# A change to a kernel

A Trainium2 kernel in raw Bass. Each change is traced through the code before it is run; then its result is given, and at the end why.

## The inputs

From the reference program:

~~~python
kernel_name = 'mk_adaln_ffn_d1_seqx_r4_5cbd36'
~~~

The reference program's inputs, by name, type and shape:

~~~text
x: float32 [32, 256, 256]
cond_2048: float32 [32, 512]
L0_cond_q_weight: float32 [256, 256]
L0_cond_k_weight: float32 [256, 256]
L0_cond_v_weight: float32 [256, 256]
L0_cond_w_weight: float32 [256, 256]
L0_cond_u_weight: float32 [256, 256]
L0_ffn_Wr: float32 [256, 8]
L0_ffn_W1: float32 [8, 256, 1024]
L0_ffn_W3: float32 [8, 256, 1024]
L0_ffn_W2: float32 [8, 1024, 256]
~~~

## The kernel

This version passes the check below. Parts that the changes do not touch are left out, as marked.

~~~python
from contextlib import ExitStack
import concourse.bass as bass
from concourse import mybir
ALU = mybir.AluOpType
ACT = mybir.ActivationFunctionType
AX = mybir.AxisListType
F32 = mybir.dt.float32
F32R = mybir.dt.float32r
BF16 = mybir.dt.bfloat16
I32 = mybir.dt.int32
U32 = mybir.dt.uint32
P = 128
B, S, D = 32, 256, 256
H, HD = 16, 16
NE, F, TOPK = 8, 1024, 2
T = B * S
CAP = -(-T * TOPK * 5 // (4 * NE))
C = D // P
# ... lines 19 to 21 left out
NBLK = CAP // BLK
# ... lines 23 to 53 stand in the diff
    def __init__(self, first, step=0, i=None):
        self.first, self.step, self.i = first, step, i
# ... lines 56 to 62 left out
    def value(self):
        return max(self.first, 0) if self.i is None else self.i * self.step + self.first
# ... lines 65 to 73 stand in the diff
    with ExitStack() as ctx:
# ... lines 75 to 77 left out
        def sb_attention(name, shape, dt=F32):
            return phase.enter_context(nc.sbuf_tensor(name, shape, dt))
        def pb(name):
            return ctx.enter_context(nc.psum_tensor(name, [P, 512], F32))
        def sem(name):
# ... lines 83 to 89 stand in the diff
        before = sb("before", [P, P], BF16)
# ... lines 91 to 102 left out
        wT = [sb_attention(f"wT{n}", [P, C, D]) for n in range(5)]
# ... lines 104 to 107 left out
        dcoef = [sb_attention(f"dcoef{n}", [P, C, B]) for n in range(5)]
# ... lines 109 to 114 left out
        rstd = sb_attention("rstd", [P, C])
# ... lines 116 to 123 stand in the diff
        vaug = [sb_attention(f"vaug{p}", [P, C, H, VW]) for p in (0, 1)]
        qst = [sb_attention(f"qst{p}", [P, H, S], BF16) for p in (0, 1)]
        kst = [sb_attention(f"kst{p}", [P, H, S], BF16) for p in (0, 1)]
        mx = sb_attention("mx", [P, C, H])
        nm = sb_attention("nm", [H, 3, S], BF16)
        nrest = sb_attention("nrest", [H, S])
        probs = [sb_attention(f"probs{n}", [P, C, S]) for n in range(8)]
# ... lines 131 to 133 left out
        on = sb_attention("on", [P, C, D])
        oT = sb_attention("oT", [P, C, S])
# ... lines 136 to 138 left out
        lg = sb_attention("lg", [P, C, NE])
# ... lines 140 to 167 left out
        banks = [pb(f"bank{n}") for n in range(8)]
        gen = banks[0:2]
        sc_ps = banks[2:4]
        st_ps = banks[4:6]
        o_ps = banks[6:8]
        gen3 = [g[:, :].rearrange("p (c n) -> p c n", c=C) for g in gen]
        filled = [sem(f"bank{n}_filled") for n in (0, 1)]
        drained = [sem(f"bank{n}_drained") for n in (0, 1)]
        w_in = sem("w_in")
# ... lines 177 to 182 stand in the diff
        numbers_ready = sem("numbers_ready")
# ... lines 184 to 194 left out
        q1_ready = sem("q1_ready")
        k1_ready = sem("k1_ready")
        q2_ready = sem("q2_ready")
        k2_ready = sem("k2_ready")
# ... lines 199 to 205 stand in the diff
        n2_ready = sem("n2_ready")
        n3_ready = sem("n3_ready")
        nm_in = sem("nm_in")
        t_filled = sem("t_filled")
        p_ready = sem("p_ready")
        av_done = sem("av_done")
# ... lines 212 to 251 left out
        WQ, WK, WV, WW, WU = range(5)
        block = ctx.enter_context(nc.Block())
        def at(i, j):
# ... lines 255 to 257 left out
        def pieces_at(i, j):
            if j % NBLK not in (1, 2, 3) or (isinstance(i, int) and j >= NBLK):
                return None, ()
            p, n = j // NBLK, 2 * (j % NBLK - 1)
# ... lines 262 to 276 stand in the diff
            for n, w in enumerate(weights):
                sp.dma_start(wload[n][:, :, :], w.rearrange("(c p) i -> p c i", p=P)).then_inc(w_in, 16)
            sp.dma_start(cond_sb[:, :], cond).then_inc(small_in, 16)
# ... lines 280 to 315 stand in the diff
            def load_expert(e):
                for n, src in enumerate((w1, w3)):
                    sp.dma_start(w_raw[:, n, :].rearrange("p (c f) -> p c f", c=C),
                                 src[bass.ds(e.value, 1), :, :].rearrange("e (c p) f -> p (e c) f", p=P))\
                        .then_inc(w_raw_in, 16)
                sp.dma_start(w_raw[:, 2, :].rearrange("p (c d) -> p c d", c=FC),
                             w2[bass.ds(e.value, 1), :, :].rearrange("e (c p) d -> p (e c) d", p=P))\
                    .then_inc(w_raw_in, 16)
# ... lines 324 to 348 stand in the diff
            sp.wait_ge(adds_out, NE * NBLK * JT * 16)
            sp.wait_ge(y_out, B * 16)
        @block.gpsimd
        def _(pool):
# ... lines 353 to 355 left out
            pool.affine_select(out=ident[:, :], in_=ident[:, :], compare_op=ALU.not_equal, fill=1.0, base=0,
                               pattern=[[-1, P]], channel_multiplier=1).then_inc(const_ready, 1)
# ... lines 358 to 360 left out
            pool.memset(minus_half[:, :], -0.5).then_inc(const_ready, 1)
            pool.iota(expert_no_i[:, :], pattern=[[1, NE]], base=0, channel_multiplier=0).then_inc(const_ready, 1)
            pool.iota(token_no[:, :], pattern=[[P, C]], base=0, channel_multiplier=1).then_inc(const_ready, 1)
# ... lines 364 to 366 left out
            pool.memset(empty[:, :, 0], T).then_inc(const_ready, 1)
            pool.memset(empty[:, :, 1], 0).then_inc(const_ready, 1)
# ... lines 369 to 375 stand in the diff
                pool.wait_ge(set_drained, n + 7)
                pool.tensor_tensor(dcoef[n][:, :, :], dcoef[n][:, :, :],
                                   minus_half[:, :].rearrange("p (c b) -> p c b", c=C), ALU.pow)\
                    .then_inc(roots_ready, 1)
            def scale_x(t, p):
                pool.wait_ge(x_in[p], (t * 16 + (32 - 16 * p)).value)
                pool.wait_ge(xn_ready, t.value)
                pool.tensor_tensor(xs[:, :, :], x_tok[p][:, :, :],
                                   s1_all[p][:, :].unsqueeze(1).to_broadcast([P, C, D]), ALU.mult)\
                    .then_inc(xs_ready, 1)
            def inverse_root(t):
                pool.wait_ge(var_ready, (t + 1).value)
# ... lines 388 to 405 stand in the diff
                        pool.indirect_dma_start(
                            out=slots, out_offset=bass.IndirectOffsetOnAxis(ap=slot_i[:, c, k:k + 1], axis=0),
                            in_=entry[:, c, k, :], in_offset=None, bounds_check=NE * CAP - 1, oob_is_err=False)\
                            .then_inc(entries_out, 16)
            def pro():
                for t, p in ((Count(0), 0), (Count(1), 1)):
# ... lines 412 to 429 stand in the diff
                        out=xe[b][:, j, :], out_offset=None, in_=y_rows,
                        in_offset=bass.IndirectOffsetOnAxis(ap=tab[b][:, j, 0:1].bitcast(U32), axis=0),
# ... lines 432 to 438 stand in the diff
                    pool.indirect_dma_start(
                        out=out_rows, out_offset=bass.IndirectOffsetOnAxis(ap=tab[b][:, j, 0:1].bitcast(U32), axis=0),
                        in_=ye[:, j, :], in_offset=None, bounds_check=T - 1, oob_is_err=False,
                        compute_op=ALU.add).then_inc(adds_out, 16)
            def last():
                pool.wait_ge(entries_out, B * C * TOPK * 16)
                pool.wait_ge(y_out, B * 16)
# ... lines 446 to 448 left out
                def blocks(i, more):
                    for j in range(2 * NBLK):
                        if more or j < 2 * NBLK - 1:
# ... lines 452 to 458 stand in the diff
                blocks(NE // 2 - 1, False)
            slots_of(pool, pro, slot, last)
        @block.scalar
        def _(act):
            act.wait_ge(d_ready, 3)
            def ev_xT(t, p):
                b = BANK["xT"]
                act.wait_ge(filled[b], uses("xT", t).value)
                act.activation(xT[:, :, :], gen3[b], ACT.Copy).then_inc(drained[b], 1)
            def first_part(t, p, use, n, parts, first):
# ... lines 469 to 475 stand in the diff
                act.wait_ge(parts_out, (t * 32 - (32 - 16 * n)).value)
            def ev_vT(t, p):
                b = BANK["vT"]
                act.wait_ge(filled[b], uses("vT", t).value)
                for c in range(C):
# ... lines 481 to 493 stand in the diff
                    .then_inc(o_drained, 1)
            def ev_oT(t, p):
                b = BANK["oT"]
                act.wait_ge(filled[b], uses("oT", t).value)
                act.activation(oT[:, :, :], gen3[b], ACT.Copy).then_inc(drained[b], 1)
            def ev_u(t, p):
                b = BANK["u"]
                act.wait_ge(filled[b], uses("u", t).value)
                for c in range(C):
                    ins = act.activation(skipT[:, c, :], gen3[b][:, c, :], ACT.Copy,
                                         scale=dcoef[WU][:, c, bass.ds(t.value, 1)])
                ins.then_inc(drained[b], 1)
            def ev_y(t, p):
                b = BANK["y"]
                act.wait_ge(y_out, (t * 16).value)
                act.wait_ge(filled[b], uses("y", t).value)
                act.activation(y_tok[:, :, :], gen3[b], ACT.Copy).then_inc(drained[b], 1)
            def ex_gap(t, p):
                act.wait_ge(gap_ready, (t + 1).value)
                act.wait_ge(pr_ready, t.value)
                act.activation(ex[:, :], gap[:, :], ACT.Exp).then_inc(ex_ready, 1)
            def pro():
                for t, p in ((Count(0), 0), (Count(1), 1)):
                    ev_xT(t, p)
                    parts_free(t, 1)
                    first_part(t, p, "q", WQ, qparts, q1_ready)
                    parts_free(t, 2)
                    first_part(t, p, "k", WK, kparts, k1_ready)
                    ev_vT(t, p)
            def split_high(e, p, n):
                act.wait_ge(w_raw_in, (e * 48 + 48).value)
                act.activation(piece(w_hi[p], n), piece(w_raw, n), ACT.Copy).then_inc(w_hi_ready, 1)
            def take_high(nb):
                act.wait_ge(up_filled, (nb * FC).value)
                for c in range(C):
                    act.wait_ge(xeT_filled, (nb * C + (c + 1)).value)
                    act.activation(xeT_hi[:, c, :], gen[c][:, :], ACT.Copy).then_inc(xeT_hi_ready, 1)
# ... lines 531 to 558 stand in the diff
                    nb = at(i, j)
                    for f in range(FC):
                        act.wait_ge(up_filled, (nb * FC + (f + 1)).value)
                        act.activation(sg[f % 2][:, :], banks[2 + f % 2][:, :], ACT.Silu).then_inc(sg_ready, 1)
# ... lines 563 to 582 left out
            slots_of(act, pro, slot, last)
# ... lines 584 to 591 stand in the diff
            dve.wait_ge(numbers_ready, 2)
            dve.tensor_scalar(expert_base[:, :], expert_no[:, :], float(CAP), None, ALU.mult).then_inc(d_ready, 1)
            dve.wait_ge(set_filled, 1)
            dve.tensor_copy(condT[:, :, :], banks[2][:, 0:4 * B].rearrange("p (c b) -> p c b", c=4))\
                .then_inc(set_drained, 1)
            dve.wait_ge(set_drained, 1)
# ... lines 598 to 605 stand in the diff
                dve.wait_ge(set_filled, n + 7)
                ps = banks[2 + n % 2][:, 0:C * B].rearrange("p (c b) -> p c b", c=C)
                dve.tensor_scalar(dcoef[n][:, :, :], ps, 1e-8, None, ALU.add).then_inc(set_drained, 1)
            dve.wait_ge(roots_ready, 5)
            dve.tensor_scalar(dcoef[WQ][:, :, :], dcoef[WQ][:, :, :], HD ** -0.5, None, ALU.mult).then_inc(d_ready, 1)
# ... lines 611 to 613 left out
            def norm(t, p):
                dve.wait_ge(xs_ready, (t + 1).value)
                for c in range(C):
# ... lines 617 to 623 stand in the diff
                ins.then_inc(aggr_ready, 1)
# ... lines 625 to 631 left out
            def rest(t, p, use, n, parts, rst, first, third):
                b = BANK[use]
                dve.wait_ge(first, (t + 1).value)
# ... lines 635 to 641 stand in the diff
                b = BANK["v"]
                dve.wait_ge(av_done, ((t - 1) * 4).value)
                dve.wait_ge(filled[b], uses("v", t).value)
# ... lines 645 to 655 stand in the diff
                dve.wait_ge(nm_in, (t * 48).value)
                dve.wait_ge(filled[b], uses("maxT", t).value)
                dve.tensor_scalar(nm[:, 0, :], ps, -1.0, None, ALU.mult).then_inc(n1_ready, 1)
                dve.wait_ge(n1_ready, (t + 1).value)
                dve.scalar_tensor_tensor(out=nrest[:, :], in0=ps, scalar=-1.0, in1=nm[:, 0, :],
                                         op0=ALU.mult, op1=ALU.subtract).then_inc(drained[b], 1)
                dve.wait_ge(drained[b], uses("maxT", t).value)
# ... lines 663 to 665 left out
            def normalise(t, p, c):
                use = ("o2a", "o2b")[c]
# ... lines 668 to 675 left out
            def ev_w(t, p):
                b = BANK["w"]
                dve.wait_ge(filled[b], uses("w", t).value)
                dve.wait_ge(drained[BANK["u"]], uses("u", t).value)
                for c in range(C):
                    ins = dve.scalar_tensor_tensor(out=yT[:, c, :], in0=gen3[b][:, c, :],
                                                   scalar=dcoef[WW][:, c, bass.ds(t.value, 1)], in1=skipT[:, c, :],
                                                   op0=ALU.mult, op1=ALU.add)
                ins.then_inc(drained[b], 1)
            def choose(t, p):
                b = BANK["lg"]
                dve.wait_ge(filled[b], uses("lg", t).value)
# ... lines 688 to 700 stand in the diff
                ins.then_inc(idx_ready, 1)
                dve.wait_ge(ex_ready, t.value)
                dve.tensor_tensor(gap[:, :], top8[:, :, 1], top8[:, :, 0], ALU.subtract).then_inc(gap_ready, 1)
# ... lines 704 to 713 left out
            def route(t, p):
# ... lines 715 to 753 left out
                dve.tensor_scalar(token_f[:, :], token_f[:, :], float(S), None, ALU.add).then_inc(token_read, 1)
                dve.wait_ge(token_read, (t * 2 + 2).value)
            def pro():
                for t, p in ((Count(0), 0), (Count(1), 1)):
# ... lines 758 to 787 stand in the diff
                dve.tensor_tensor(piece(w_lo[p], n), piece(w_raw, n), piece(w_hi[p], n), ALU.subtract)\
# ... lines 789 to 826 left out
                blocks(NE // 2 - 1, False)
# ... lines 828 to 834 stand in the diff
            ins.then_inc(set_filled, 1)
            pe.wait_ge(w_in, 5 * 16)
            for n in range(5):
                pe.wait_ge(set_drained, n)
# ... lines 839 to 867 left out
            def a_xT(t, p):
                b = begin("xT", t)
                pe.wait_ge(xn_ready, (t + 1).value)
                transposes(gen3[b], xn).then_inc(filled[b], 1)
            def a_proj(t, p, use, n):
                pe.wait_ge(drained[BANK["xT"]], uses("xT", t).value)
                project(begin(use, t), wT[n], xT)
            def a_v(t, p):
# ... lines 876 to 905 stand in the diff
                pe.wait_ge(p_ready, (t * H + (4 * g + 4)).value)
# ... lines 907 to 912 left out
                ins.then_inc(av_done, 1)
            def d_o2(t, p, c):
                use = ("o2a", "o2b")[c]
                b = begin(use, t)
                pe.wait_ge(o_drained, (t * 2 + 2).value)
                for g in range(4):
                    ins = pe.transpose(gen[b][:, g * P:(g + 1) * P], oTa[:, g, c * P:(c + 1) * P], ident[:, :])
                ins.then_inc(filled[b], 1)
            def d_oT(t, p):
                b = begin("oT", t)
                pe.wait_ge(drained[BANK["o2a"]], uses("o2a", t).value)
                pe.wait_ge(drained[BANK["o2b"]], uses("o2b", t).value)
                transposes(gen3[b], on).then_inc(filled[b], 1)
            def d_w(t, p):
                b = begin("w", t)
                pe.wait_ge(drained[BANK["oT"]], uses("oT", t).value)
                project(b, wT[WW], oT)
            def d_u(t, p):
                project(begin("u", t), wT[WU], vT[p])
            def d_y(t, p):
                b = begin("y", t)
                pe.wait_ge(drained[BANK["w"]], uses("w", t).value)
# ... lines 935 to 940 stand in the diff
                                        start=(k == 0), stop=(k == C - 1))
                ins.then_inc(filled[b], 1)
            def r_counts(t, p):
                b = begin("rt", t)
                pe.wait_ge(chosen_ready, (t + 1).value)
                pe.matmul(gen[b][:, 0:C * NE], before[:, :], chosen[:, :, :].rearrange("p c e -> p (c e)"),
                          start=True, stop=True)
                pe.matmul(gen[b][:, C * NE:2 * C * NE], ones[:, :], chosen[:, :, :].rearrange("p c e -> p (c e)"),
                          start=True, stop=True).then_inc(filled[b], 1)
            def pro():
                pe.wait_ge(d_ready, 3)
                for t, p in ((Count(0), 0), (Count(1), 1)):
                    a_xT(t, p)
# ... lines 954 to 990 stand in the diff
                for c in range(C):
# ... lines 992 to 1020 left out
            def blocks(i, more):
                for j in range(2 * NBLK):
# ... lines 1023 to 1027 left out
                    half = Count(i * NBLK + (j + 1) // 2) if isinstance(i, int) else Count((j + 1) // 2, NBLK, i)
# ... lines 1029 to 1056 left out
~~~

## The check

Each version is built for the chip and then run in the instruction-level simulator with its race detector on. The run must end, and the outputs must be finite and agree with the reference within bounds. A version can fail by a data race, a semaphore race, a deadlock, NaN or inf, wrong values, a read of memory that it has not written, or a refusal by the build. The simulator fills memory that was never written with NaN and refuses most reads of bytes that still belong to an earlier tile.

## Change 1, to the kernel above

~~~diff
--- before.py
+++ after.py
@@ -23,31 +23,33 @@
 PIECES = 6
 PIECE = 3 * C * F // PIECES
 assert NBLK * BLK == CAP and S == D == C * P
+CONSTANTS = 14
 CLAMP = 10000.0
 FAR = 65536.0
-Q_PARTS = (0, 0, 1, 0, 2, 1)
-K_PARTS = (0, 1, 0, 2, 0, 1)
-KS = HD * len(Q_PARTS)
+Q_RUNS = ((0, 3, 0, False), (3, 2, 0, False), (5, 1, 0, False))
+K_RUNS = ((0, 3, 0, True), (3, 2, 1, True), (5, 1, 2, True))
+KS = HD * 6
 KM = KS + 3
+STACK_LOADS = sum(pairs if same else 1 for _, pairs, _, same in Q_RUNS + K_RUNS)
+HG = H // C
+LAG = 4
 VW = 32
-BANK = {"maxT": 1, "o2a": 0, "o2b": 1, "xT": 0, "oT": 1, "q": 0, "w": 1, "u": 0,
-        "k": 1, "y": 0, "lg": 1, "vT": 0, "v": 1, "rt": 0}
-A_USES = ("xT", "q", "k", "vT", "v")
-SLOT_USES = ("maxT", "o2a", "o2b", "xT", "oT", "q", "w", "u", "k", "y", "lg", "vT", "v", "rt")
+BANK = {"xT": 0, "o2a": 1, "o2b": 0, "q": 1, "k": 0, "oT": 1, "w": 0, "lg": 1, "y": 0, "u": 1,
+        "vT": 0, "rt": 1, "v": 0, "maxT": 1}
+SLOT_USES = (("xT", 2), ("o2a", -1), ("o2b", -1), ("q", 2), ("k", 2), ("oT", -1), ("w", -1), ("lg", -1),
+             ("y", -1), ("u", 0), ("vT", 2), ("rt", -1), ("v", 1), ("maxT", 1))
+PRO_USES = (("xT", 0), ("q", 0), ("k", 0), ("vT", 0), ("v", 0), ("xT", 1), ("q", 1), ("k", 1), ("vT", 1), ("maxT", 0))
 def bank_counts():
     n, at = [0, 0], {}
     def use(name, t):
         n[BANK[name]] += 1
         at[name, t] = n[BANK[name]]
-    for t in (0, 1):
-        for u in A_USES:
-            use(u, t)
-    use("maxT", 0)
-    for s in range(B):
-        for u in SLOT_USES:
-            t = s + 2 if u in A_USES else s + 1 if u == "maxT" else s
-            if t < B:
-                use(u, t)
+    for name, t in PRO_USES:
+        use(name, t)
+    for s in range(B + 1):
+        for name, ahead_by in SLOT_USES:
+            if 0 <= s + ahead_by < B:
+                use(name, s + ahead_by)
     return at, n
 COUNTS, BANK_TOTAL = bank_counts()
 class Count:
@@ -65,9 +67,9 @@
 def uses(name, t):
     if t.i is None:
         return Count(COUNTS[name, t.first])
-    ahead = COUNTS[name, t.first + t.step] - COUNTS[name, t.first]
-    assert ahead == COUNTS[name, t.first + 2 * t.step] - COUNTS[name, t.first + t.step]
-    return Count(COUNTS[name, t.first], ahead, t.i)
+    at = [COUNTS[name, t.first + n * t.step] for n in (1, 2, 3)]
+    assert at[2] - at[1] == at[1] - at[0]
+    return Count(2 * at[0] - at[1], at[1] - at[0], t.i)
 def ahead(eng, count):
     return count.value if count.i is None else eng.compute_val(count.value)
 def adaln_moe(nc, x, cond, wq, wk, wv, ww, wu, wr, w1, w3, w2, out):
@@ -83,7 +85,7 @@
             return ctx.enter_context(nc.semaphore(name))
         y_rows = nc.dram_tensor("y_rows", [T, D], F32, kind="Internal").ap()
         slots = nc.dram_tensor("slot_table", [NE * CAP, 2], I32, kind="Internal").ap()
-        parts_rows = nc.dram_tensor("parts_rows", [2, 2, 3, D, S], BF16, kind="Internal").ap()
+        parts_rows = nc.dram_tensor("parts_rows", [2, 2, C, 3, P, S], BF16, kind="Internal").ap()
         x_rows = x.rearrange("b s d -> (b s) d")
         out_rows = out.rearrange("b s d -> (b s) d")
         ident = sb("ident", [P, P])
@@ -116,8 +118,8 @@
         minus_half = sb_attention("minus_half", [P, C * B])
         xn = sb_attention("xn", [P, C, D])
         xT = sb_attention("xT", [P, C, S])
-        qparts = sb_attention("qparts", [P, 3, C, S], BF16)
-        kparts = sb_attention("kparts", [P, 3, C, S], BF16)
+        qparts = sb_attention("qparts", [P, C, 3, S], BF16)
+        kparts = sb_attention("kparts", [P, C, 3, S], BF16)
         qrest = sb_attention("qrest", [P, C, S])
         krest = sb_attention("krest", [P, C, S])
         vT = [sb_attention(f"vT{p}", [P, C, S]) for p in (0, 1)]
@@ -177,6 +179,7 @@
         small_in = sem("small_in")
         const_ready = sem("const_ready")
         const_step = sem("const_step")
+        rows_zero = sem("rows_zero")
         set_filled = sem("set_filled")
         set_drained = sem("set_drained")
         sq_ready = sem("sq_ready")
@@ -199,7 +202,7 @@
         q3_ready = sem("q3_ready")
         k3_ready = sem("k3_ready")
         parts_out = sem("parts_out")
-        stack_in = [sem(f"stack_in{p}") for p in (0, 1)]
+        stack_in = [[sem(f"stack{half}_in{p}") for p in (0, 1)] for half in range(C)]
         s_filled = sem("s_filled")
         s_drained = sem("s_drained")
         n1_ready = sem("n1_ready")
@@ -262,15 +265,17 @@
             return (Count(2 * i + p + 1) if isinstance(i, int) else Count(p + 1, 2, i)), (n, n + 1)
         def last_one(i, j):
             return isinstance(i, int) and j == 2 * NBLK - 1
+        def has(s, ahead_by):
+            return s.i is not None or 0 <= s.first + ahead_by < B
         def slots_of(eng, pro, slot, last):
             pro()
-            for p in (0, 1):
-                slot(Count(p), p, True)
-            with eng.Fori(1, B // 2 - 1) as i:
-                for p in (0, 1):
-                    slot(Count(p, 2, i), p, True)
-            for p in (0, 1):
-                slot(Count(B - 2 + p), p, False)
+            for s in (0, 1, 2):
+                slot(Count(s), s % 2)
+            with eng.Fori(1, (B - 4) // 2) as i:
+                slot(Count(1, 2, i), 1)
+                slot(Count(2, 2, i), 0)
+            for s in range(B - 3, B + 1):
+                slot(Count(s), s % 2)
             last()
         @block.sync
         def _(sp):
@@ -280,36 +285,40 @@
             sp.dma_start(wr_sb[:, :, :], wr.rearrange("(c p) e -> p c e", p=P)).then_inc(small_in, 16)
             def load_x(t, p):
                 met = ahead(sp, t - 1)
-                sp.wait_ge(const_ready, 12)
+                sp.wait_ge(const_ready, CONSTANTS)
                 sp.wait_ge(xs_ready, met)
                 sp.dma_start(x_tok[p][:, :, :], x[bass.ds(t.value, 1), :, :].rearrange("b (c p) d -> p (b c) d", p=P))\
                     .then_inc(x_in[p], 16)
                 sp.dma_start(s1_all[p][:, :], cond[bass.ds(t.value, 1), 0:D].to_broadcast([P, D])).then_inc(x_in[p], 16)
-            def stack(t, p):
-                for parts, st, first, third, n0, order in (
-                        (qparts, qst, q1_ready, q3_ready, 1, Q_PARTS), (kparts, kst, k1_ready, k3_ready, 2, K_PARTS)):
+            def store_parts(t, p):
+                for n, (parts, first, third) in enumerate(((qparts, q1_ready, q3_ready), (kparts, k1_ready, k3_ready))):
                     sp.wait_ge(first, (t + 1).value)
                     sp.wait_ge(third, (t + 1).value)
-                    sp.dma_start(parts_rows[n0 - 1, p].rearrange("n (c p) s -> p n c s", p=P), parts[:, :, :, :])\
+                    sp.dma_start(parts_rows[n, p].rearrange("c n m s -> m c n s"), parts[:, :, :, :])\
                         .then_inc(parts_out, 16)
-                    met = ahead(sp, t * 32 + 16 * n0)
-                    sp.wait_ge(const_ready, 12)
-                    sp.wait_ge(parts_out, met)
-                    sp.wait_ge(t_filled, ((t - 1) * H).value)
-                    for n, part in enumerate(order):
-                        sp.dma_start(st[p][n * HD:(n + 1) * HD, :, :],
-                                     parts_rows[n0 - 1, p, part].rearrange("(h d) s -> d h s", d=HD))\
-                            .then_inc(stack_in[p], 16)
+            def load_stack(t, p, half):
+                met = ahead(sp, t * 32 + 32)
+                sp.wait_ge(const_ready, CONSTANTS)
+                sp.wait_ge(parts_out, met)
+                sp.wait_ge(t_filled, ((t - 2) * H + HG * (half + 1)).value)
+                for n, st, runs in ((0, qst, Q_RUNS), (1, kst, K_RUNS)):
+                    for row, pairs, part, same in runs:
+                        src = parts_rows[n, p, half, part:part + (1 if same else pairs)]\
+                            .rearrange("n (d h) s -> (n d) (h s)", h=HG)
+                        for r in range(pairs if same else 1):
+                            rows = slice((row + r) * HD, (row + (r + 1 if same else pairs)) * HD)
+                            sp.dma_start(st[p][rows, half * HG:(half + 1) * HG, :].rearrange("r h s -> r (h s)"), src)\
+                                .then_inc(stack_in[half][p], 16)
             def max_rows(t, p):
                 met = ahead(sp, t + 1)
-                sp.wait_ge(const_ready, 12)
+                sp.wait_ge(const_ready, CONSTANTS)
                 sp.wait_ge(n3_ready, met)
                 sp.wait_ge(t_filled, ((t - 1) * H).value)
                 for n in range(3):
                     sp.dma_start(qst[p][KS + n:KS + n + 1, :, :], nm[:, n, :]).then_inc(nm_in, 16)
             def store_y(t, p):
                 met = ahead(sp, uses("y", t))
-                sp.wait_ge(const_ready, 12)
+                sp.wait_ge(const_ready, CONSTANTS)
                 sp.wait_ge(drained[BANK["y"]], met)
                 sp.dma_start(y_rows[bass.ds((t * S).value, S), :].rearrange("(c p) d -> p c d", p=P), y_tok[:, :, :])\
                     .then_inc(y_out, 16)
@@ -324,25 +333,35 @@
             def pro():
                 load_x(Count(0), 0)
                 load_x(Count(1), 1)
-                stack(Count(0), 0)
+                store_parts(Count(0), 0)
+                load_stack(Count(0), 0, 0)
+                load_stack(Count(0), 0, 1)
+                load_x(Count(2), 0)
+                store_parts(Count(1), 1)
+                load_stack(Count(1), 1, 0)
                 max_rows(Count(0), 0)
-                stack(Count(1), 1)
+                load_stack(Count(1), 1, 1)
                 sp.dma_start(out_rows.rearrange("(p n) d -> p (n d)", p=P),
                              x_rows.rearrange("(p n) d -> p (n d)", p=P)).then_inc(out_is_x, 16)
                 load_expert(Count(0))
-            def slot(s, p, more):
-                if more:
-                    load_x(s + 2, p)
-                if more or p == 0:
+            def slot(s, p):
+                if has(s, 3):
+                    load_x(s + 3, 1 - p)
+                if has(s, 2):
+                    store_parts(s + 2, p)
+                if has(s, -1):
+                    store_y(s - 1, 1 - p)
+                if has(s, 2):
+                    load_stack(s + 2, p, 0)
+                if has(s, 1):
                     max_rows(s + 1, 1 - p)
-                if more:
-                    stack(s + 2, p)
-                store_y(s, p)
+                if has(s, 2):
+                    load_stack(s + 2, p, 1)
             def last():
                 with sp.Fori(1, NE) as i:
                     e = Count(0, 1, i)
                     met = ahead(sp, e * PIECES)
-                    sp.wait_ge(const_ready, 12)
+                    sp.wait_ge(const_ready, CONSTANTS)
                     sp.wait_ge(w_lo_ready, met)
                     load_expert(e)
             slots_of(sp, pro, slot, last)
@@ -369,7 +388,7 @@
             pool.wait_ge(const_step, 4)
             for p in (0, 1):
                 pool.memset(vaug[p][:, :, :, HD:HD + 1], 1.0).then_inc(const_ready, 1)
-            pool.wait_ge(const_ready, 12)
+            pool.wait_ge(const_ready, CONSTANTS)
             pool.dma_start(slots.rearrange("(p n) w -> p (n w)", p=P), empty[:, :, :].rearrange("p n w -> p (n w)"))\
                 .then_inc(table_empty, 16)
             for n in range(5):
@@ -388,18 +407,18 @@
                 pool.tensor_tensor(rstd[:, :], var[:, :], minus_half[:, 0:C], ALU.pow).then_inc(rstd_ready, 1)
             def small_parts(t, use, parts, rest, second, third):
                 met = ahead(pool, uses(use, t))
-                pool.wait_ge(const_ready, 12)
+                pool.wait_ge(const_ready, CONSTANTS)
                 pool.wait_ge(drained[BANK[use]], met)
-                pool.tensor_copy(parts[:, 1, :, :], rest[:, :, :]).then_inc(second, 1)
+                pool.tensor_copy(parts[:, :, 1, :], rest[:, :, :]).then_inc(second, 1)
                 pool.wait_ge(second, (t + 1).value)
-                pool.tensor_tensor(parts[:, 2, :, :], rest[:, :, :], parts[:, 1, :, :], ALU.subtract)\
+                pool.tensor_tensor(parts[:, :, 2, :], rest[:, :, :], parts[:, :, 1, :], ALU.subtract)\
                     .then_inc(third, 1)
             def split(t, p):
                 small_parts(t, "q", qparts, qrest, q2_ready, q3_ready)
                 small_parts(t, "k", kparts, krest, k2_ready, k3_ready)
             def enter(t, p):
                 met = ahead(pool, t + 1)
-                pool.wait_ge(const_ready, 12)
+                pool.wait_ge(const_ready, CONSTANTS)
                 pool.wait_ge(entry_ready, met)
                 for c in range(C):
                     for k in range(TOPK):
@@ -412,18 +431,23 @@
                     scale_x(t, p)
                     inverse_root(t)
                     split(t, p)
+                scale_x(Count(2), 0)
+                inverse_root(Count(2))
                 pool.wait_ge(table_empty, 16)
-            def slot(s, p, more):
-                if more:
-                    scale_x(s + 2, p)
-                    inverse_root(s + 2)
+            def slot(s, p):
+                if has(s, 2):
                     split(s + 2, p)
-                enter(s, p)
+                if has(s, 3):
+                    scale_x(s + 3, 1 - p)
+                if has(s, -1):
+                    enter(s - 1, 1 - p)
+                if has(s, 3):
+                    inverse_root(s + 3)
             def fetch(nb, b):
                 pool.dma_start(tab[b][:, :, :], slots[bass.ds((nb * BLK).value, BLK), :].rearrange("(p j) w -> p j w", j=JT))\
                     .then_inc(tab_in, 16)
                 met = ahead(pool, nb * 16 + 16)
-                pool.wait_ge(const_ready, 12)
+                pool.wait_ge(const_ready, CONSTANTS)
                 pool.wait_ge(tab_in, met)
                 for j in range(JT):
                     pool.indirect_dma_start(
@@ -432,7 +456,7 @@
                         bounds_check=T - 1, oob_is_err=False).then_inc(xe_in[b], 16)
             def add(nb, b):
                 met = ahead(pool, nb + 1)
-                pool.wait_ge(const_ready, 12)
+                pool.wait_ge(const_ready, CONSTANTS)
                 pool.wait_ge(ye_act, met)
                 pool.wait_ge(ye_dve, (nb + 1).value)
                 for j in range(JT):
@@ -452,7 +476,7 @@
                             fetch(at(i, j + 1), (j + 1) % 2)
                         add(at(i, j), j % 2)
                         met = ahead(pool, (at(i, j) + 1) * (JT * 16))
-                        pool.wait_ge(const_ready, 12)
+                        pool.wait_ge(const_ready, CONSTANTS)
                         pool.wait_ge(adds_out, met)
                 with pool.Fori(0, NE // 2 - 1) as i:
                     blocks(i, True)
@@ -469,7 +493,7 @@
                 b = BANK[use]
                 act.wait_ge(filled[b], uses(use, t).value)
                 for c in range(C):
-                    ins = act.activation(parts[:, 0, c, :], gen3[b][:, c, :], ACT.Copy,
+                    ins = act.activation(parts[:, c, 0, :], gen3[b][:, c, :], ACT.Copy,
                                          scale=dcoef[n][:, c, bass.ds(t.value, 1)])
                 ins.then_inc(first, 1)
             def parts_free(t, n):
@@ -481,13 +505,12 @@
                     ins = act.activation(vT[p][:, c, :], gen3[b][:, c, :], ACT.Copy,
                                          scale=dcoef[WV][:, c, bass.ds(t.value, 1)])
                 ins.then_inc(drained[b], 1)
-            def exps(t, p, g):
-                if g >= 2:
-                    act.wait_ge(av_done, (t * 4 + (g - 1)).value)
-                for h in range(4 * g, 4 * g + 4):
-                    act.wait_ge(t_filled, (t * H + (h + 1)).value)
-                    act.activation(probs[h % 8][:, :, :], st_ps[h % 2][:, :].rearrange("p (c q) -> p c q", c=C),
-                                   ACT.Exp).then_inc(p_ready, 1)
+            def exps(t, p, h):
+                if h in (8, 12):
+                    act.wait_ge(av_done, (t * 4 + (h // 4 - 1)).value)
+                act.wait_ge(t_filled, (t * H + (h + 1)).value)
+                act.activation(probs[h % 8][:, :, :], st_ps[h % 2][:, :].rearrange("p (c q) -> p c q", c=C),
+                               ACT.Exp).then_inc(p_ready, 1)
             def ev_o(t, p, n):
                 act.wait_ge(av_done, (t * 4 + (2 * n + 2)).value)
                 act.activation(oTa[:, 2 * n:2 * n + 2, :], o_ps[n][:, :].rearrange("p (g q) -> p g q", g=2), ACT.Copy)\
@@ -531,28 +554,34 @@
             def hidden_high(nb, f):
                 act.wait_ge(h_ready, (nb * FC + (f + 1)).value)
                 act.activation(hid_hi[:, f, :], hid[f % 2][:, :], ACT.Copy).then_inc(h_hi_ready, 1)
-            def slot(s, p, more):
-                for g in range(4):
-                    exps(s, p, g)
-                    if g == 3:
+            def slot(s, p):
+                for i in range(H + LAG):
+                    if i >= LAG and has(s, 0):
+                        exps(s, p, i - LAG)
+                    if i == 0 and has(s, 2):
+                        ev_xT(s + 2, p)
+                    if i == 2 and has(s, 2):
+                        parts_free(s + 2, 1)
+                        first_part(s + 2, p, "q", WQ, qparts, q1_ready)
+                    if i == 3 and has(s, 2):
+                        parts_free(s + 2, 2)
+                        first_part(s + 2, p, "k", WK, kparts, k1_ready)
+                    if i == 4 and has(s, -1):
+                        ev_oT(s - 1, 1 - p)
+                    if i == 9 and has(s, -1):
+                        ev_y(s - 1, 1 - p)
+                    if i == 10 and has(s, 0):
+                        ev_u(s, p)
+                    if i == 11 and has(s, 2):
+                        ev_vT(s + 2, p)
+                    if i == 12 and has(s, -1):
+                        ex_gap(s - 1, 1 - p)
+                    if i == 14 and has(s, 0):
                         ev_o(s, p, 0)
-                ev_o(s, p, 1)
-                if more:
-                    ev_xT(s + 2, p)
-                ev_oT(s, p)
-                if more:
-                    parts_free(s + 2, 1)
-                    first_part(s + 2, p, "q", WQ, qparts, q1_ready)
-                ev_u(s, p)
-                if more:
-                    parts_free(s + 2, 2)
-                    first_part(s + 2, p, "k", WK, kparts, k1_ready)
-                ev_y(s, p)
-                ex_gap(s, p)
-                if more:
-                    ev_vT(s + 2, p)
-                if s.i is None and s.first == 1:
-                    for n in range(PIECES):
+                if has(s, 0):
+                    ev_o(s, p, 1)
+                for n in range(PIECES):
+                    if s.i is None and s.first == B - 2 + n // 2:
                         split_high(Count(0), 0, n)
             def blocks(i, more):
                 for j in range(2 * NBLK):
@@ -584,8 +613,12 @@
         @block.vector
         def _(dve):
             for p in (0, 1):
+                dve.memset(kst[p][KS:P, :, :], 0.0).then_inc(rows_zero, 1)
+                dve.memset(qst[p][KS:P, :, :], 0.0).then_inc(const_ready, 1)
+            dve.wait_ge(rows_zero, 2)
+            for p in (0, 1):
                 dve.memset(kst[p][KS:KM, :, :], 1.0).then_inc(const_ready, 1)
-            dve.wait_ge(const_ready, 12)
+            dve.wait_ge(const_ready, CONSTANTS)
             dve.tensor_copy(expert_no[:, :], expert_no_i[:, :]).then_inc(numbers_ready, 1)
             dve.tensor_copy(token_f[:, :], token_no[:, :]).then_inc(numbers_ready, 1)
             dve.memset(base[:, 0, :], 0.0).then_inc(base_step, 1)
@@ -598,8 +631,14 @@
             dve.tensor_tensor(condsq[:, :, :], condT[:, :, :], condT[:, :, :], ALU.mult).then_inc(sq_ready, 1)
             for n in range(5):
                 dve.wait_ge(set_filled, n + 2)
-                dve.tensor_copy(wT[n][:, :, :], banks[2 + (n + 1) % 2][:, :].rearrange("p (c o) -> p c o", c=C))\
-                    .then_inc(set_drained, 1)
+                src = banks[2 + (n + 1) % 2][:, :].rearrange("p (c o) -> p c o", c=C)
+                for c in range(C):
+                    if n in (WQ, WK):
+                        dst = wT[n][:, c, :].rearrange("p (k d h) -> p k h d", k=C, d=HD)
+                        ins = dve.tensor_copy(dst, src[:, c, :].rearrange("p (k h d) -> p k h d", k=C, d=HD))
+                    else:
+                        ins = dve.tensor_copy(wT[n][:, c, :], src[:, c, :])
+                ins.then_inc(set_drained, 1)
                 dve.wait_ge(set_drained, n + 2)
                 dve.tensor_tensor(squares[n][:, :, :], wT[n][:, :, :], wT[n][:, :, :], ALU.mult).then_inc(sq_ready, 1)
             for n in range(5):
@@ -617,7 +656,7 @@
                     ins = dve.bn_stats(stats[:, c, :], xs[:, c, :])
                 ins.then_inc(stats_ready, 1)
                 met = ahead(dve, t + 1)
-                dve.wait_ge(const_ready, 12)
+                dve.wait_ge(const_ready, CONSTANTS)
                 dve.wait_ge(stats_ready, met)
                 for c in range(C):
                     ins = dve.bn_aggr(mv[:, c, :], stats[:, c, :])
@@ -635,7 +674,7 @@
                 dve.wait_ge(third, t.value)
                 for c in range(C):
                     ins = dve.scalar_tensor_tensor(out=rst[:, c, :], in0=gen3[b][:, c, :],
-                                                   scalar=dcoef[n][:, c, bass.ds(t.value, 1)], in1=parts[:, 0, c, :],
+                                                   scalar=dcoef[n][:, c, bass.ds(t.value, 1)], in1=parts[:, c, 0, :],
                                                    op0=ALU.mult, op1=ALU.subtract)
                 ins.then_inc(drained[b], 1)
             def ev_v(t, p):
@@ -645,11 +684,10 @@
                 for c in range(C):
                     ins = dve.tensor_copy(vaug[p][:, c, :, 0:HD], gen3[b][:, c, :].rearrange("p (h d) -> p h d", d=HD))
                 ins.then_inc(drained[b], 1)
-            def maxima(t, p, g):
-                for h in range(4 * g, 4 * g + 4):
-                    dve.wait_ge(s_filled, (t * H + (h + 1)).value)
-                    dve.tensor_reduce(mx[:, :, h], sc_ps[h % 2][:, :].rearrange("p (c k) -> p c k", c=C), AX.X, ALU.max)\
-                        .then_inc(s_drained, 1)
+            def maxima(t, p, h):
+                dve.wait_ge(s_filled, (t * H + (h + 1)).value)
+                dve.tensor_reduce(mx[:, :, h], sc_ps[h % 2][:, :].rearrange("p (c k) -> p c k", c=C), AX.X, ALU.max)\
+                    .then_inc(s_drained, 1)
             def minus_max(t, p):
                 b = BANK["maxT"]
                 ps = gen[b][0:H, 0:S]
@@ -688,13 +726,13 @@
                 dve.tensor_scalar(lg[:, :, :], gen[b][:, 0:C * NE].rearrange("p (c e) -> p c e", c=C), CLAMP, -CLAMP,
                                   ALU.min, ALU.max).then_inc(drained[b], 1)
                 met = ahead(dve, uses("lg", t))
-                dve.wait_ge(const_ready, 12)
+                dve.wait_ge(const_ready, CONSTANTS)
                 dve.wait_ge(drained[b], met)
                 for c in range(C):
                     ins = dve.max(top8[:, c, :], lg[:, c, :])
                 ins.then_inc(top_ready, 1)
                 met = ahead(dve, t + 1)
-                dve.wait_ge(const_ready, 12)
+                dve.wait_ge(const_ready, CONSTANTS)
                 dve.wait_ge(top_ready, met)
                 for c in range(C):
                     ins = dve.max_index(idx8[:, c, :], top8[:, c, :], lg[:, c, :])
@@ -758,30 +796,38 @@
                     norm(t, p)
                     rest(t, p, "q", WQ, qparts, qrest, q1_ready, q3_ready)
                     rest(t, p, "k", WK, kparts, krest, k1_ready, k3_ready)
-                    ev_v(t, p)
-                for g in range(4):
-                    maxima(Count(0), 0, g)
+                    if p == 0:
+                        ev_v(t, p)
+                for h in range(H):
+                    maxima(Count(0), 0, h)
                 minus_max(Count(0), 0)
-            def slot(s, p, more):
-                if more:
-                    norm(s + 2, p)
-                if more or p == 0:
-                    for g in range(4):
-                        maxima(s + 1, 1 - p, g)
-                    minus_max(s + 1, 1 - p)
-                normalise(s, p, 0)
-                normalise(s, p, 1)
-                if more:
-                    rest(s + 2, p, "q", WQ, qparts, qrest, q1_ready, q3_ready)
-                ev_w(s, p)
-                if more:
-                    rest(s + 2, p, "k", WK, kparts, krest, k1_ready, k3_ready)
-                choose(s, p)
-                if more:
-                    ev_v(s + 2, p)
-                route(s, p)
-                if s.i is None and s.first == 1:
-                    for n in range(PIECES):
+                norm(Count(2), 0)
+            def slot(s, p):
+                for i in range(H + LAG):
+                    if i < H and has(s, 1):
+                        maxima(s + 1, 1 - p, i)
+                    if i == 1 and has(s, -1):
+                        normalise(s - 1, 1 - p, 0)
+                    if i == 2 and has(s, -1):
+                        normalise(s - 1, 1 - p, 1)
+                    if i == 3 and has(s, 2):
+                        rest(s + 2, p, "q", WQ, qparts, qrest, q1_ready, q3_ready)
+                    if i == 4 and has(s, 2):
+                        rest(s + 2, p, "k", WK, kparts, krest, k1_ready, k3_ready)
+                    if i == 7 and has(s, -1):
+                        ev_w(s - 1, 1 - p)
+                    if i == 9 and has(s, -1):
+                        choose(s - 1, 1 - p)
+                    if i == 13 and has(s, -1):
+                        route(s - 1, 1 - p)
+                    if i == 14 and has(s, 1):
+                        ev_v(s + 1, 1 - p)
+                    if i == 15 and has(s, 1):
+                        minus_max(s + 1, 1 - p)
+                    if i == 16 and has(s, 3):
+                        norm(s + 3, 1 - p)
+                for n in range(PIECES):
+                    if s.i is None and s.first == B - 2 + n // 2:
                         split_low(Count(0), 0, n)
             def split_low(e, p, n):
                 dve.wait_ge(w_hi_ready, (e * PIECES + (n + 1)).value)
@@ -828,7 +874,7 @@
             slots_of(dve, pro, slot, last)
         @block.tensor
         def _(pe):
-            pe.wait_ge(const_ready, 12)
+            pe.wait_ge(const_ready, CONSTANTS)
             pe.wait_ge(small_in, 32)
             for c in range(4):
                 ins = pe.transpose(banks[2][:, c * B:(c + 1) * B], cond_sb[:, c * P:(c + 1) * P], ident[0:B, 0:B])
@@ -876,30 +922,28 @@
                 b = begin("v", t)
                 pe.wait_ge(drained[BANK["vT"]], uses("vT", t).value)
                 transposes(gen3[b], vT[p]).then_inc(filled[b], 1)
-            def scores(t, p, g):
-                if g == 0:
-                    pe.wait_ge(stack_in[p], (t * 96 + (192 - 96 * p)).value)
-                for h in range(4 * g, 4 * g + 4):
-                    pe.wait_ge(s_drained, (t * H + (h - 1)).value)
-                    for c in range(C):
-                        ins = pe.matmul(sc_ps[h % 2][:, c * S:(c + 1) * S], qst[p][0:KS, h, c * P:(c + 1) * P],
-                                        kst[p][0:KS, h, :], start=True, stop=True)
-                    ins.then_inc(s_filled, 1)
+            def scores(t, p, h):
+                if h % HG == 0:
+                    pe.wait_ge(stack_in[h // HG][p], (t * (8 * STACK_LOADS) + (16 - 8 * p) * STACK_LOADS).value)
+                pe.wait_ge(s_drained, (t * H + (h - 1)).value)
+                for c in range(C):
+                    ins = pe.matmul(sc_ps[h % 2][:, c * S:(c + 1) * S], qst[p][0:KS, h, c * P:(c + 1) * P],
+                                    kst[p][0:KS, h, :], start=True, stop=True)
+                ins.then_inc(s_filled, 1)
             def max_t(t, p):
                 b = begin("maxT", t)
                 pe.wait_ge(s_drained, (t * H + H).value)
                 for c in range(C):
                     ins = pe.transpose(gen[b][0:H, c * P:(c + 1) * P], mx[:, c, :], ident[:, :])
                 ins.then_inc(filled[b], 1)
-            def shifted(t, p, g):
-                if g == 0:
+            def shifted(t, p, h):
+                if h == 0:
                     pe.wait_ge(nm_in, (t * 48 + 48).value)
-                for h in range(4 * g, 4 * g + 4):
-                    pe.wait_ge(p_ready, (t * H + (h - 1 if h >= 2 else 0)).value)
-                    for c in range(C):
-                        ins = pe.matmul(st_ps[h % 2][:, c * S:(c + 1) * S], kst[p][0:KM, h, c * P:(c + 1) * P],
-                                        qst[p][0:KM, h, :], start=True, stop=True)
-                    ins.then_inc(t_filled, 1)
+                pe.wait_ge(p_ready, (t * H + (h - 1 if h >= 2 else 0)).value)
+                for c in range(C):
+                    ins = pe.matmul(st_ps[h % 2][:, c * S:(c + 1) * S], kst[p][:, h, c * P:(c + 1) * P],
+                                    qst[p][:, h, :], start=True, stop=True)
+                ins.then_inc(t_filled, 1)
             def values(t, p, g):
                 if g == 0:
                     pe.wait_ge(o_drained, (t * 2).value)
@@ -935,6 +979,7 @@
                 transposes(gen3[b], yT).then_inc(filled[b], 1)
             def d_lg(t, p):
                 b = begin("lg", t)
+                pe.wait_ge(drained[BANK["w"]], uses("w", t).value)
                 for c in range(C):
                     for k in range(C):
                         ins = pe.matmul(gen[b][:, c * NE:(c + 1) * NE], yT[:, k, c * P:(c + 1) * P], wr_sb[:, k, :],
@@ -954,37 +999,47 @@
                     a_proj(t, p, "q", WQ)
                     a_proj(t, p, "k", WK)
                     a_proj(t, p, "vT", WV)
-                    a_v(t, p)
-                for g in range(4):
-                    scores(Count(0), 0, g)
+                    if p == 0:
+                        a_v(t, p)
+                for h in range(H):
+                    scores(Count(0), 0, h)
                 max_t(Count(0), 0)
-            def slot(s, p, more):
-                for g in range(5):
-                    if g < 4:
-                        shifted(s, p, g)
-                    if g >= 1:
-                        if more or p == 0:
-                            scores(s + 1, 1 - p, g - 1)
-                        values(s, p, g - 1)
-                if more or p == 0:
-                    max_t(s + 1, 1 - p)
-                d_o2(s, p, 0)
-                d_o2(s, p, 1)
-                if more:
-                    a_xT(s + 2, p)
-                d_oT(s, p)
-                if more:
-                    a_proj(s + 2, p, "q", WQ)
-                d_w(s, p)
-                d_u(s, p)
-                if more:
-                    a_proj(s + 2, p, "k", WK)
-                d_y(s, p)
-                d_lg(s, p)
-                if more:
-                    a_proj(s + 2, p, "vT", WV)
-                    a_v(s + 2, p)
-                r_counts(s, p)
+            def slot(s, p):
+                for i in range(H + LAG):
+                    if i < H and has(s, 1):
+                        scores(s + 1, 1 - p, i)
+                    if i >= LAG and has(s, 0):
+                        shifted(s, p, i - LAG)
+                    if i in (9, 13, 17, 19) and has(s, 0):
+                        values(s, p, {9: 0, 13: 1, 17: 2, 19: 3}[i])
+                    if i == 0 and has(s, 2):
+                        a_xT(s + 2, p)
+                    if i == 1 and has(s, -1):
+                        d_o2(s - 1, 1 - p, 0)
+                    if i == 2 and has(s, -1):
+                        d_o2(s - 1, 1 - p, 1)
+                    if i == 2 and has(s, 2):
+                        a_proj(s + 2, p, "q", WQ)
+                    if i == 3 and has(s, 2):
+                        a_proj(s + 2, p, "k", WK)
+                    if i == 4 and has(s, -1):
+                        d_oT(s - 1, 1 - p)
+                    if i == 6 and has(s, -1):
+                        d_w(s - 1, 1 - p)
+                    if i == 8 and has(s, -1):
+                        d_lg(s - 1, 1 - p)
+                    if i == 9 and has(s, -1):
+                        d_y(s - 1, 1 - p)
+                    if i == 10 and has(s, 0):
+                        d_u(s, p)
+                    if i == 11 and has(s, 2):
+                        a_proj(s + 2, p, "vT", WV)
+                    if i == 12 and has(s, -1):
+                        r_counts(s - 1, 1 - p)
+                    if i == 13 and has(s, 1):
+                        a_v(s + 1, 1 - p)
+                    if i == 15 and has(s, 1):
+                        max_t(s + 1, 1 - p)
             def turn(nb, half, b):
                 pe.wait_ge(xeT_lo_ready, (nb * C).value)
                 pe.wait_ge(xe_in[b], ((half + 1) * (JT * 16)).value)
~~~

### Trace

**Step 1. Inventory.**
- Constants: CONSTANTS=14, Q_RUNS/K_RUNS replace Q_PARTS/K_PARTS. STACK_LOADS, HG, LAG, a new BANK map and use order are added.
- `uses`: new linear form. `parts_rows` becomes [2,2,C,3,P,S]. qparts and kparts become [P,C,3,S].
- Semaphores: `rows_zero` is new, and `stack_in` is split by half and parity.
- `slots_of`: slots 0..32, with a loop for 3..28.
- SP: `stack` is split into `store_parts` and `load_stack`, with a new slot order.
- Pool: the prologue runs one x ahead, and `enter` is one slot later.
- ACT, DVE, PE: work is interleaved per head. wT[WQ] and wT[WK] columns are permuted. Padding rows 96..127 of qst and kst are zeroed, and `shifted` reads all 128 rows.

**Step 2. Constants and padding.** Is 14 reachable? The old total of 12 included two kst ones-memsets. The new `dve.memset(qst[p][KS:P, :, :], 0.0).then_inc(const_ready, 1)` adds two, giving 14. The zero memsets of kst raise rows_zero to 2, and `dve.wait_ge(rows_zero, 2)` precedes the ones at 96..98. Rows 99..127 are therefore zero in both operands, and qst rows 96..98 are filled by `max_rows` after const_ready 14. Start partition 96 is a quadrant start. The 128-row product reads only written bytes.

**Step 3. Split-product terms.** Q rows carry parts 0,1,2,0,1,0 and K rows carry 0,0,0,1,1,2. The pairs are 00,10,20,01,11,02. The old lists gave 00,01,10,02,20,11, which is the same set, so the scores keep their terms.

**Step 4. Head permutation.** The source column k*128+h*16+d goes to k*128+d*8+h in wT. The squares come from the permuted wT, so dcoef partitions follow. The stack source `"n (d h) s -> (n d) (h s)"` with h=8 reads partition d*8+h of half k as row d, head h. The d stride is 8*S, and 16 of them make P*S, so (n d) merges. The destination of 48, 32 or 16 rows by 8*256 matches, and head k*8+h lands at `half * HG + h`. The copy from PSUM has three free dims, and one increment sits on the last of two in-order DVE copies. The values agree.

**Step 5. stack_in.** STACK_LOADS = 3 + (3+2+1) = 9, so each half gets 144 per t. For p=0, t=0 the wait is 144, and for t=2 it is 144+144=288. For p=1, t=1 it is 72+72=144, and t=3 gives 288. These are full totals, so no partial mixture meets them.

**Step 6. Bank counts.** PE slot order is xT, o2a, o2b, q, k, oT, w, lg, y, u, vT, rt, v, maxT, which equals SLOT_USES. The prologue is xT,q,k,vT,v for 0, xT,q,k,vT for 1, then maxT 0, which equals PRO_USES. For `uses` with at n=1,2,3: the value at i=1 is 2a0-a1+(a1-a0)=a0, which is right. The loop runs i=1..13, slots 3..28, and the tail is 29..32. From slot 1 to 29 every use exists except ahead-by-2 in slots past 29, so the middle is regular.

**Step 7. Reuse of stacks and DRAM parts.** Can `store_parts(s+2)` overwrite parts_rows still read by load_stack(s)? PE's scores(s) in slot s-1 waited for both halves of stack_in. a_proj(s+2,"q") comes later on PE, and q1_ready follows from it. That orders the store. load_stack(s+2, half 0) waits for t_filled s*16+8 and half 1 for s*16+16, so shifted(s) has finished with those heads. max_rows(s+1) waits for s*16, which covers the previous user of that parity.

**Step 8. parts_out, steady slots.** The old `stack` waited on parts_out between the q store and the k store. The new `store_parts` issues q, waits only on `first` and `third` for k, then issues k, both with `.then_inc(parts_out, 16)`. ACT still waits `parts_out, (t * 32 - (32 - 16 * n))`. Can n=1 be met by the k store? In slot s, t=s+2, the wait is (s+1)*32+16. ACT first did ev_xT(s+2), filled by PE after `scores(s + 1, 1 - p, 0)`. That waited for stack_in of s+1, whose loads were issued after parts_out reached (s+2)*32. Both stores have landed, so in slots the wait is already decided.

**Step 9. parts_out, prologue.** At t=1, n=1 ACT waits for 32-16=16. SP's store_parts(0) issues the q store (+16), then after k1_ready 1 and k3_ready 1 the k store (+16). Does anything finish the q store first? k1_ready(0) comes from ACT after parts_free(0,2), a wait for 0. k3_ready(0) is Pool. Neither waits on parts_out.

Does anything before ACT's wait imply that the loads happened? PE's prologue runs a_xT(1) before any scores(0). norm(1) follows xs_ready 2, which follows split(0), and none of these names parts_out. SP's own wait for 32 is in load_stack(0), which ACT does not see.

So two DMAs are in flight on one semaphore while ACT waits for 16. The Trainium skill's DMA page says completion is not FIFO per issuing engine, and that two in-flight DMAs sharing a semaphore can fill each other's count. A mixture of the two stores' increments can let ACT overwrite `parts[:, c, 0, :]` of qparts while the q store still reads it. This is a wait that different increments can meet.

**Step 10. Does another wait rescue it?** `ev_xT(1)` waits for filled only, and first_part's remaining wait is filled q(1), from PE. PE's begin waits on drained counts raised by DVE's rest(0). None depends on a store. The n=2 wait for 32 is a full total, and SP cannot issue q store 1 before its own wait for 32.

**Step 11. Progress.** values(0) at i=9 needs p_ready 4, and shifted 0..3 ran at i=4..7. exps(8) needs av_done +1 from i=9, and exps(12) needs +2 from i=13. shifted(14) at i=18 waits for p_ready 13, which is met. DVE choose at 9 follows lg at 8. DVE maxima and PE scores advance head by head. SP's load_stack half 1 follows max_rows, which needs minus_max at i=15 in the same slot. No cycle appears.

**Step 12. vT, vaug, skipT.** d_u(s) at i=10 reads vT[p] before the vT projection at 11 refills it. ev_v(s+1) waits for av_done s*4, so vaug[1-p] is free. ev_u(s) comes after ev_w(s-1), since d_lg waits on w drained before d_u. The xn and route waits are left out.

**Step 13. Weighing.** Values, counts and layout hold. The one open fault is the prologue wait for parts_out 16 after the wait between the stores vanished. It appears early and does not depend on data. It would be reported as an ambiguous semaphore wait, with the qparts overwrite as its data-race form. The remaining doubt is whether the detector treats two stores of one queue as ordered.

Verdict before the run: it fails with a semaphore race (chance of passing: 36 in 100).

### Result

The version failed with a semaphore race.

~~~text
SemaphoreRace: Activation (I-1592) waits for semaphore $131 parts_out >= 16, which can be met by SP (I-69) (incremented it to 16) and also by SP (I-72) (incremented it to 32): on hardware the wait may pass after either.
~~~

## Trying a fix

Step 9 found this: Activation's parts_out >= 16 is the t=1, n=1 call of parts_free; SP's I-69 and I-72 are store_parts(0)'s q and k stores. A repair needs a count that no mixture meets; the full t * 32 does so without stalling SP between the stores.

~~~diff
--- before.py
+++ after.py
@@ -498,5 +498,5 @@
                 ins.then_inc(first, 1)
             def parts_free(t, n):
-                act.wait_ge(parts_out, (t * 32 - (32 - 16 * n)).value)
+                act.wait_ge(parts_out, (t * 32).value)
             def ev_vT(t, p):
                 b = BANK["vT"]
~~~

At t=1 the wait becomes 32, both stores of t=0; the next increment needs q1_ready 2, which ACT raises after the wait. Both t=0 stores need only work that ACT issued earlier, so no cycle arises. In slots the count names stores issued one slot before. The n=2 wait keeps its value. The remaining risk is a second fault hidden behind this one, perhaps in the left-out waits of xn, route or the expert phase. Chance of passing: 76 in 100.

The patched version passed the check.

The run confirms that a wait for `(t * 32).value` passes the check; the patched version was not run on a chip. It cures the fault but over-orders: at t=1 ACT refills qparts only after the k store too, giving up that overlap. The forecast's "only work that ACT issued earlier" is false: the t=0 stores also need Pool's `q3_ready` and `k3_ready`, hence DVE's `rest`, though no cycle results.

## Why change 1 failed

The deciding rule is the Trainium skill's, on its DMA page: completion is not FIFO per issuing engine, and two DMAs in flight on one semaphore can fill each other's count. The old `stack` ran `sp.wait_ge(parts_out, met)` between the stores, so q had landed before k was issued.

A chip could be harmed: a mixture of both stores' increments could let ACT overwrite qparts under the q store's read. That overwrite itself was not run.

The trace in hindsight. Step 9 decided it, with the wait of 16 at t=1 and both t=0 stores in flight. Step 8 holds for the steady slots, where `load_stack` had already waited for (s+2)\*32.

The result settles Step 13's doubt for this wait: the detector does not take the increments of these two stores of one queue on `parts_out` to land in order. The patched version changes one `parts_out` wait and leaves the lines on head permutation, stack counts (9 loads, 144 per half), bank counts and progress alone, so its pass bears out those closures in the simulator. Step 10 leaned on PE's `begin`, which is left out. Step 12 set aside the left-out xn and route waits.

To carry over. When a change moves or removes a wait between two DMAs that increment one semaphore, recompute every wait on it, on every engine and in the prologue too, and check that each increment that a wait does not count is ordered after the wait or after the increments that it counts.
